# A change to a kernel

A Trainium2 kernel in raw Bass. Each change is traced through the code before it is run; then its result is given, and at the end why.

## The inputs

From the reference program:

~~~python
kernel_name = 'mk_recurrent_d1_jaxref_r8_f1a464'
_drawn_inputs = setup_inputs
def setup_inputs(seed: int=0):
    np.random.seed(seed)
    _w = jnp.asarray
    def _L0_attn_setup():
        import jax, jax.numpy as jnp
        import numpy as np
        HIDDEN = 256
        HEADS = 16
        HEAD_DIM = HIDDEN // HEADS
        NEG = -10000000000.0
        key = jax.random.key(seed)
        k1, k2, k3 = jax.random.split(key, 3)
        x = jax.random.normal(k1, (2, 256, HIDDEN), dtype=jnp.float32)
        w_qkv = jax.random.normal(k2, (HIDDEN, 3 * HIDDEN), dtype=jnp.float32) / np.sqrt(HIDDEN)
        w_out = jax.random.normal(k3, (HIDDEN, HIDDEN), dtype=jnp.float32) / np.sqrt(HIDDEN)
        return {'x': x, 'w_qkv': w_qkv, 'w_out': w_out}
    _L0_attn_in = _L0_attn_setup()
    def _L0_ffn_setup():
        import jax, jax.numpy as jnp
        import numpy as np
        N_BLOCKS = 6
        DIM = 256
        HIDDEN = 4 * DIM
        LN_EPS = 1e-05
        W_SCALE = 0.02
        def _block(x, w1, b1, w2, b2):
            h = jax.nn.gelu(jnp.einsum('bsd,hd->bsh', x, w1) + b1, approximate=False)
            return jnp.einsum('bsh,dh->bsd', h, w2) + b2 + x
        def _layernorm(x, g, b):
            mu = jnp.mean(x, axis=-1, keepdims=True)
            var = jnp.mean(jnp.square(x - mu), axis=-1, keepdims=True)
            return (x - mu) * jax.lax.rsqrt(var + LN_EPS) * g + b
        key = jax.random.key(seed)
        ks = jax.random.split(key, 4)
        x = jax.random.normal(ks[0], (4, 256, DIM), dtype=jnp.float32)
        W1 = jax.random.normal(ks[1], (N_BLOCKS, HIDDEN, DIM), dtype=jnp.float32) * W_SCALE
        B1 = jnp.zeros((N_BLOCKS, HIDDEN), dtype=jnp.float32)
        W2 = jax.random.normal(ks[2], (N_BLOCKS, DIM, HIDDEN), dtype=jnp.float32) * W_SCALE
        B2 = jnp.zeros((N_BLOCKS, DIM), dtype=jnp.float32)
        LN_G = jnp.ones((N_BLOCKS - 1, DIM), dtype=jnp.float32)
        LN_B = jnp.zeros((N_BLOCKS - 1, DIM), dtype=jnp.float32)
        return {'x': x, 'W1': W1, 'B1': B1, 'W2': W2, 'B2': B2, 'LN_G': LN_G, 'LN_B': LN_B}
    _L0_ffn_in = _L0_ffn_setup()
    _d = {'L0_attn_x': _L0_attn_in['x'], 'L0_attn_w_qkv': _L0_attn_in['w_qkv'], 'L0_attn_w_out': _L0_attn_in['w_out'], 'L0_ffn_W1': _L0_ffn_in['W1'], 'L0_ffn_B1': _L0_ffn_in['B1'], 'L0_ffn_W2': _L0_ffn_in['W2'], 'L0_ffn_B2': _L0_ffn_in['B2'], 'L0_ffn_LN_G': _L0_ffn_in['LN_G'], 'L0_ffn_LN_B': _L0_ffn_in['LN_B']}
    _x0 = _d['L0_attn_x']
    _d['L0_attn_x'] = jax.random.normal(jax.random.fold_in(jax.random.key(seed), 1), (4, 1024, 256), dtype=_x0.dtype)
    del _x0
    return _d
def setup_inputs(seed=0):
    import zlib
    import numpy as np
    out = dict(_drawn_inputs(seed))
    spreads = {'L0_ffn_B1': (0.0, 0.8),
     'L0_ffn_B2': (0.0, 0.363),
     'L0_ffn_LN_G': (1.0, 0.568),
     'L0_ffn_LN_B': (0.0, 0.443)}
    factors = {}
    for name, (base, spread) in spreads.items():
        noise = np.random.default_rng([zlib.crc32(name.encode()), seed]).standard_normal(out[name].shape)
        drawn = base * np.exp(spread * noise) if base else spread * noise
        out[name] = jnp.asarray(drawn.astype(out[name].dtype))
    for name, factor in factors.items():
        out[name] = (out[name] * factor).astype(out[name].dtype)
    return out
~~~

## The kernel

This version passes the check below. Parts that the changes do not touch are left out, as marked.

~~~python
from contextlib import ExitStack
import concourse.bass as bass
from concourse import mybir
F32 = mybir.dt.float32
F32R = mybir.dt.float32r
BF16 = mybir.dt.bfloat16
ALU = mybir.AluOpType
ACT = mybir.ActivationFunctionType
AX_X = mybir.AxisListType.X
P = 128
BATCH, SEQ, DIM = 4, 1024, 256
TOK = BATCH * SEQ
HEADS, HD = 16, 16
HALVES = DIM // P
GT = 512
TILES = GT // P
# ... lines 17 to 19 left out
HID = 4 * DIM
CH = HID // P
EPS = 1e-5
HG = 4
QT = SEQ // P
BANK = 512
# ... lines 26 to 31 left out
N_GROUPS = BATCH * HG
AHEAD = 10
LOADS = 4
RELOADS = 3
FLAT = 2 * HG * SEQ // P
PAIR_BUFS = 3
# ... lines 38 to 47 left out
def max_pieces():
    pieces = []
    for qt in range(QT):
        for half in range(1 + qt // HG):
# ... lines 52 to 59 left out
def lay_out_stacks(sp, scratch, ones, n, laid):
    bt, hg = divmod(n, HG)
    for to, src, order in ((scratch["sq"], scratch["q"], (0, 0, 1)), (scratch["sk"], scratch["k"], (0, 1, 0))):
        for side in range(2):
            first = HG * HD * hg + PAIR * HD * side
# ... lines 65 to 67 left out
    for name, first, rows in (("sk", STACK, SPARE), ("sq", STACK, SPARE), ("sk", SIDE + STACK, PARTS)):
        to = scratch[name][n, first:first + rows, :, :].rearrange("a c (t q) -> a (c t) q", q=P)
        sp.dma_start(to, ones[0:rows].broadcast_to([rows, PAIR * QT, P])).then_inc(laid, 16)
# ... lines 71 to 86 left out
def augment(nc, pool, keep, n):
    bt, hg = divmod(n, HG)
    pool.wait_ge(keep["v_loaded"][bt % 2], 16 * (bt // 2 + 1))
    values = keep["vb"][(AHEAD + bt) % 2][:, :, HG * HD * hg:HG * HD * (hg + 1)].rearrange("p t (h d) -> p t h d", d=HD)
    nc.gpsimd.tensor_copy(keep["va"][n % 2][:, :, :, 0:HD], values).then_inc(keep["v_ready"], 1)
class MaxSearch:
    def __init__(s, nc, b, scratch, keep):
# ... lines 94 to 98 left out
        s.mx = [b.sb(f"x_mx{u}", [P, 2, HG, QT]) for u in range(2)]
        s.nm = b.sb("x_nm", [P, PARTS, HG * QT])
        s.nmt = b.sb("x_nmt", [PARTS * HG * QT, P])
        s.loaded = [b.sem(f"x_loaded{u}") for u in range(2)]
        s.done, s.maxed = b.sem("x_done"), b.sem("x_maxed")
        s.chain, s.nm_ready, s.stored = b.sem("x_chain"), b.sem("x_nm_ready"), b.sem("x_stored")
        s.visits = []
        for m in range(N_GROUPS):
            for p in range(NP):
                s.visits.append((m, p))
                if m and p == TURN_AFTER:
                    s.visits.append((m - 1, NP))
        s.visits.append((N_GROUPS - 1, NP))
        s.at = {visit: i for i, visit in enumerate(s.visits)}
# ... lines 113 to 126 left out
    def store(s, sp, m):
        sp.wait_ge(s.maxed, 2 * s.at[m, NP] + 2)
        for part in range(PARTS):
            for side in range(2):
                first = part * HG * QT + side * PAIR * QT
                row = SIDE * side + STACK + part
                to = s.scratch["sq"][m, row:row + 1, :, :].rearrange("a c (t q) -> a (c t) q", q=P)
                sp.dma_start(to, s.nmt[first:first + PAIR * QT, :]).then_inc(s.stored, 16)
    def pe_visit(s, pe, s_ps, v, whole):
        m, p = s.visits[v]
        if p == NP:
            pe.wait_ge(s.nm_ready, m + 1)
            pe.wait_ge(s.maxed, 2 * v)
            s.nc.tensor.transpose(s_ps[0:PARTS * HG * QT, 0, 0:P], s.nm[:].rearrange("p a m -> p (a m)"), s.ident[:]).then_inc(s.done, 1)
# ... lines 141 to 143 left out
        qt, half, first, columns, keys = PIECES[p]
        for c in range(columns):
            for side in range(2):
                if c == 0 and v:
                    pe.wait_ge(s.maxed, 2 * v - 1 + side)
                rows = slice(0, P) if whole else slice(SIDE * side, SIDE * side + STACK)
                i = s.nc.tensor.matmul(s_ps[:, side, c * keys:(c + 1) * keys], s.of_side(m, side)[rows, first + c, qt * P:(qt + 1) * P],
                                       s.k[m % 2][rows, first + c, half * BANK:half * BANK + keys], start=True, stop=True)
        i.then_inc(s.done, 1)
    def dve_visit(s, dve, s_ps, v):
        m, p = s.visits[v]
        dve.wait_ge(s.done, v + 1)
        if p == NP:
            if m:
                dve.wait_ge(s.stored, STORES * m)
            s.nc.vector.tensor_copy(s.nmt[:], s_ps[0:PARTS * HG * QT, 0, 0:P]).then_inc(s.maxed, 2)
            return
        qt, half, first, columns, keys = PIECES[p]
        mx = s.mx[m % 2]
        if qt // HG != half:
            s.nc.vector.reduce_max(mx[:, half, first::PAIR, qt], s_ps[:, :, 0:keys], AX_X).then_inc(s.maxed, 2)
        else:
            for side in range(2):
                for c in range(columns):
                    h = PAIR * side + first + c
                    i = s.nc.vector.tensor_tensor_reduce(s.unused[:, v % 2, side, c * keys:(c + 1) * keys], s_ps[:, side, c * keys:(c + 1) * keys],
                                                         s.causal[:, BANK - keys:BANK], 1.0, NEG, ALU.add, ALU.max, mx[:, half, h:h + 1, qt])
                i.then_inc(s.maxed, 1)
        if m and p < 3:
            s.dve_negate(dve, m - 1, p)
    def dve_negate(s, dve, m, step):
        mx, nc = s.mx[m % 2], s.nc
        flat = mx[:, 0, :, :].rearrange("p h t -> p (h t)")
        if step == 0:
            dve.wait_ge(s.maxed, 2 * s.at[m, NP - 1] + 2)
            nc.vector.tensor_tensor(mx[:, 0, :, QT // 2:QT], mx[:, 0, :, QT // 2:QT], mx[:, 1, :, QT // 2:QT], ALU.max).then_inc(s.chain, 1)
        elif step == 1:
            dve.wait_ge(s.chain, 2 * m + 1)
            nc.vector.tensor_scalar(s.nm[:, 0, :].bitcast(F32R), flat, -1.0, None, ALU.mult).then_inc(s.chain, 1)
        else:
            dve.wait_ge(s.chain, 2 * m + 2)
            nc.vector.scalar_tensor_tensor(s.nm[:, 1, :].bitcast(F32R), flat, -1.0, s.nm[:, 0, :], ALU.mult, ALU.subtract).then_inc(s.nm_ready, 1)
# ... lines 186 to 189 left out
def split_piece(nc, dve, keep, par, g, high, high_count):
# ... lines 191 to 194 left out
    nc.vector.tensor_copy(w2h[:, g, :], raw2).then_inc(high, 1)
    dve.wait_ge(high, high_count)
# ... lines 197 to 204 left out
def project(nc, x, wqkv, w1t, w2t, scratch, keep):
    xres, ident = keep["xres"], keep["ident"]
    with ExitStack() as ctx:
        b = Bufs(nc, ctx)
        w_raw = b.sb("p_w_raw", [P, HALVES, 3 * DIM])
        wh, wl = (keep[n][1][:, :, 0:3 * DIM] for n in ("w1h", "w1l"))
        gth = [b.sb(f"p_gth{u}", [P, HALVES, GT], F32R) for u in range(2)]
        gtl = [b.sb(f"p_gtl{u}", [P, HALVES, GT], F32R) for u in range(2)]
        part = [[part_tile(keep, u, m) for m in range(4)] for u in range(2)]
        vout = [b.sb(f"p_vout{u}", [P, TILES, DIM]) for u in range(2)]
# ... lines 215 to 218 left out
        tr_ps = b.ps("p_tr_ps", [P, HALVES, GT])
        qk_ps = [b.ps(f"p_qk_ps{m}", [P, GT]) for m in range(4)]
        v_ps = b.ps("p_v_ps", [P, TILES, DIM])
# ... lines 222 to 224 left out
        rstd_ready, normed = b.sem("p_rstd_ready"), b.sem("p_normed")
# ... lines 226 to 235 left out
        def _(sp):
            xg = x.rearrange("(g j p) d -> g p j d", p=P, j=TILES)
            def load_x(g):
                sp.dma_start(xres[:, TILES * g:TILES * (g + 1), :], xg[g]).then_inc(x_loaded[g], 16)
# ... lines 240 to 281 left out
        def _(dve):
            def statistics(g):
                u = g % 2
                dve.wait_ge(x_loaded[g], 16)
                for j in range(TILES):
                    i = nc.vector.bn_stats(stats[u][:, j, :], xres[:, TILES * g + j, :])
# ... lines 288 to 294 left out
            def norm(g):
                u = g % 2
                dve.wait_ge(rstd_ready, g + 1)
                for j in range(TILES):
                    i = nc.vector.tensor_scalar(xres[:, TILES * g + j, :], xres[:, TILES * g + j, :], mv[u][:, j, 0:1],
                                                rstd[u][:, j:j + 1], ALU.subtract, ALU.mult)
                i.then_inc(normed, 1)
            def low(g):
# ... lines 303 to 306 left out
            def split_low(g, m):
                to = part[g % 2][m]
                dve.wait_ge(part0_done, 4 * g + m + 1)
                nc.vector.scalar_tensor_tensor(to[:, 1, :], qk_ps[m][:], 0.25 if m < 2 else 1.0,
                                               to[:, 0, :].bitcast(F32), ALU.mult, ALU.subtract).then_inc(part1_done, 1)
# ... lines 312 to 315 left out
            low(0)
# ... lines 317 to 319 left out
            for g in range(GROUPS):
# ... lines 321 to 326 left out
                if g + 1 < GROUPS:
                    low(g + 1)
# ... lines 329 to 333 left out
        def _(act):
            def high(g):
# ... lines 336 to 345 left out
            high(0)
            for g in range(GROUPS):
                part0(g, 0)
                part0(g, 1)
                if g + 1 < GROUPS:
                    high(g + 1)
# ... lines 352 to 358 left out
        def _(pe):
            pe.wait_ge(ident_ready, 2)
            def transpose(g):
                pe.wait_ge(normed, g + 1)
                if g:
                    pe.wait_ge(low_done, g)
                for c in range(HALVES):
                    for j in range(TILES):
                        i = nc.tensor.transpose(tr_ps[:, c, j * P:(j + 1) * P], xres[:, TILES * g + j, c * P:(c + 1) * P], ident[:])
# ... lines 368 to 370 left out
            for g in range(GROUPS):
                u = g % 2
                pe.wait_ge(low_done, g + 1)
                for m in range(4):
# ... lines 375 to 379 left out
                    for c in range(HALVES):
                        for w, t in ((wh, gth), (wh, gtl), (wl, gth)):
                            i = nc.tensor.matmul(qk_ps[m][:], w[:, c, cols], t[u][:, c, :],
                                                 start=(c == 0 and w is wh and t is gth),
                                                 stop=(c == HALVES - 1 and w is wl))
# ... lines 385 to 387 left out
                for j in range(TILES):
                    for c in range(HALVES):
                        for t, w in ((gth, wh), (gth, wl), (gtl, wh)):
                            first = c == 0 and t is gth and w is wh
                            i = nc.tensor.matmul(v_ps[:, j, :], t[u][:, c, j * P:(j + 1) * P],
                                                 w[:, c, 2 * DIM:3 * DIM], start=(first and j % 2 == 0),
                                                 stop=(c == HALVES - 1 and t is gtl), skip_group_check=True)
                i.then_inc(v_done, 1)
def mlp(nc, w1t, w2t, b1, b2, ln_g, ln_b, scratch, keep, search):
    xres, ident = keep["xres"], keep["ident"]
# ... lines 398 to 403 left out
    with ExitStack() as ctx:
        b = Bufs(nc, ctx)
        b1s = [b.sb(f"m_b1s{u}", [P, CH]) for u in range(2)]
        b2s = [b.sb(f"m_b2s{u}", [P, 1, DIM]) for u in range(2)]
        lng = [b.sb(f"m_lng{u}", [P, 1, DIM]) for u in range(2)]
        lnb = [b.sb(f"m_lnb{u}", [P, 1, DIM]) for u in range(2)]
        xth = [b.sb(f"m_xth{u}", [P, HALVES, GT], F32R) for u in range(2)]
        xtl = [b.sb(f"m_xtl{u}", [P, HALVES, GT], F32R) for u in range(2)]
# ... lines 412 to 419 left out
        y_ps = b.ps("m_y_ps", [P, TILES, DIM])
        tr_ps = b.ps("m_tr_ps", [P, HALVES, GT])
        s_ps = b.ps("m_s_ps", [P, 2, BANK])
# ... lines 423 to 433 left out
        VISITS = search.at[AHEAD, 0]
        FROM = 3
        AT = {}
        for v in range(VISITS):
            n = 6 * (SLOTS - FROM) * v // VISITS
            AT.setdefault(CH * (FROM + n // 6) + 1 + n % 6, []).append(v)
        SLOT_OF = {v: n // CH for n, visits in AT.items() for v in visits}
# ... lines 441 to 443 left out
        def _(sp):
            def load_bias(i):
                sp.dma_start(b1s[i % 2][:], b1[i]).then_inc(bias_loaded[i % 2], 16)
                sp.dma_start(b2s[i % 2][:, 0, :], b2[i:i + 1, :].broadcast_to([P, DIM])).then_inc(bias_loaded[i % 2], 16)
            def load_ln(i):
                sp.dma_start(lng[i % 2][:, 0, :], ln_g[i:i + 1, :].broadcast_to([P, DIM])).then_inc(ln_loaded[i % 2], 16)
                sp.dma_start(lnb[i % 2][:, 0, :], ln_b[i:i + 1, :].broadcast_to([P, DIM])).then_inc(ln_loaded[i % 2], 16)
# ... lines 451 to 455 left out
            for t in range(SLOTS + 1):
# ... lines 457 to 468 left out
                if t == 1:
                    sp.wait_ge(keep["laid"], 3 * LAYING * 16)
                    sp.wait_ge(cleared, 6)
                    for m in range(2):
                        search.load(sp, m)
                if t + 2 == N_GROUPS - HG:
                    for m in range(4):
                        sp.wait_ge(keep["part_stored"][1][m], 16 * PAIRS)
                if t + 2 < N_GROUPS:
                    lay_out_stacks(sp, scratch, keep["ones"], t + 2, keep["laid"])
                if t == N_GROUPS:
                    sp.wait_ge(keep["laid"], N_GROUPS * LAYING * 16)
                for m in range(N_GROUPS):
                    if SLOT_OF.get(search.at[m, NP]) == t - 1:
                        search.store(sp, m)
                    if SLOT_OF.get(search.at[m, NP - 1]) == t - 1:
                        sp.wait_ge(keep["laid"], (min(t + 2, N_GROUPS - 1) + 1) * LAYING * 16)
                        search.load(sp, m + 2)
                        if m == AHEAD - 2:
                            load_values(sp, scratch, keep, 0)
                if t == LAST + 2:
                    sp.wait_ge(w2_done, 2 * CH * LAST)
                    for n in range(2):
                        sp.wait_ge(search.stored, STORES * (n + 1))
# ... lines 493 to 496 left out
        def _(pool):
# ... lines 498 to 500 left out
            for stack in (*search.q, *search.apart, *search.k):
                nc.gpsimd.memset(stack.bitcast(F32), 0.0).then_inc(cleared, 1)
            for t in range(SLOTS):
                i, g = divmod(t, GROUPS)
                xx = xres[:, TILES * g:TILES * (g + 1), :]
# ... lines 506 to 508 left out
                nc.gpsimd.tensor_tensor(xx, xx, b2s[i % 2][:].broadcast_to([P, TILES, DIM]), ALU.add).then_inc(b2_added, 1)
# ... lines 510 to 515 left out
        def _(act):
            act.preload_act_table(ACT.Gelu)
            def high(t):
                act.wait_ge(transposed, t + 1)
                nc.scalar.activation(xth[t % 2][:], tr_ps[:], ACT.Copy).then_inc(xth_done, 1)
            def half_tanh(t):
# ... lines 522 to 526 left out
                xx = xres[:, TILES * (t % GROUPS):TILES * (t % GROUPS) + TILES, :]
                nc.scalar.activation(keep["tanh"], xx, ACT.Tanh, scale=0.5).then_inc(tanh_done, 1)
            high(0)
            for n in range(CHUNKS):
# ... lines 531 to 541 left out
                if k == 3 and t + 1 < SLOTS:
                    high(t + 1)
# ... lines 544 to 546 left out
        def _(dve):
# ... lines 548 to 550 left out
            def add_y(t, half):
                dve.wait_ge(w2_done, 2 * (CH * t + CH - 1) + 1 + half)
                xx = xres[:, TILES * (t % GROUPS) + 2 * half:TILES * (t % GROUPS) + 2 * half + 2, :]
                nc.vector.tensor_tensor(xx, y_ps[:, 2 * half:2 * half + 2, :], xx, ALU.add).then_inc(y_added, 1)
            def epilogue(t, k):
                xx = xres[:, TILES * (t % GROUPS):TILES * (t % GROUPS) + TILES, :]
# ... lines 557 to 559 left out
                if t >= NORMED:
                    if k == 5:
                        dve.wait_ge(tanh_done, t - LAST + 1)
                        nc.vector.scalar_tensor_tensor(xx, keep["tanh"], 1.0, xx, ALU.add, ALU.mult).then_inc(gated, 1)
# ... lines 564 to 569 left out
                elif k == 3:
# ... lines 571 to 574 left out
                elif k == 4:
                    dve.wait_ge(mean_done, t + 1)
                    nc.vector.tensor_scalar(var[:], mv[:, :, 1], EPS, None, ALU.add).then_inc(var_ready, 1)
                elif k == 5:
# ... lines 579 to 581 left out
                    for j in range(TILES):
                        i = nc.vector.scalar_tensor_tensor(xx[:, j, :], xx[:, j, :], mv[:, j, 0:1], lng[par][:, 0, :], ALU.subtract, ALU.mult)
                    i.then_inc(scaled, 1)
                elif k == 6:
# ... lines 586 to 588 left out
                    for j in range(TILES):
                        i = nc.vector.scalar_tensor_tensor(xx[:, j, :], xx[:, j, :], rstd[:, j:j + 1], lnb[par][:, 0, :], ALU.mult, ALU.add)
                    i.then_inc(x_ready, 1)
            low_x(0)
            for n in range(CHUNKS):
# ... lines 594 to 606 left out
                for v in AT.get(n, ()):
                    search.dve_visit(dve, s_ps, v)
            epilogue(SLOTS - 1, 0)
        @block.tensor
        def _(pe):
            def turn(t):
# ... lines 613 to 617 left out
                for c in range(HALVES):
                    for j in range(TILES):
                        i = nc.tensor.transpose(tr_ps[:, c, j * P:(j + 1) * P], xres[:, TILES * g + j, c * P:(c + 1) * P], ident[:])
                i.then_inc(transposed, 1)
            def up(n):
# ... lines 623 to 630 left out
                for c in range(HALVES):
                    for w, x in ((w1h, xth), (w1h, xtl), (w1l, xth)):
                        m = nc.tensor.matmul(h_ps[n % 2][:], w[i % 2][:, c, k * P:(k + 1) * P], x[t % 2][:, c, :],
                                             start=(c == 0 and w is w1h and x is xth), stop=(c == HALVES - 1 and w is w1l))
                m.then_inc(w1_done, 1)
            def down(n):
# ... lines 637 to 639 left out
                for j in range(TILES):
                    if k == 0 and t and j % 2 == 0:
                        pe.wait_ge(y_added, 2 * t - 1 + j // 2)
                    for h, w in ((hidh, w2h), (hidh, w2l), (hidl, w2h)):
                        m = nc.tensor.matmul(y_ps[:, j, :], h[n % 4][:, j * P:(j + 1) * P], w[par][:, k, :],
                                             start=(k == 0 and j % 2 == 0 and h is hidh and w is w2h),
                                             stop=(k == CH - 1 and h is hidl), skip_group_check=True)
# ... lines 647 to 649 left out
            for n in range(CHUNKS + 2):
# ... lines 651 to 654 left out
                if n >= 2:
                    down(n - 2)
                for v in AT.get(n, ()):
                    search.pe_visit(pe, s_ps, v, True)
def attention_steps():
    def part(kt, col=0):
        half = kt // HG
        return half, kt, P * kt, BANK * (half + 1), col
    def far(kt):
        return 1, kt, BANK, 2 * BANK, 0
    return [[part(0)], [part(1), part(3, BANK - P)], [far(0)], [part(2), part(6, BANK // 2)],
            [far(1)], [far(2)], [far(3)], [part(4)], [part(5), part(7, BANK - P)]]
STEPS = attention_steps()
NS = len(STEPS)
FOURS = 3
NU = 2 * NS
LAST_STEP = [FOURS, NS - 1]
DIAGONALS = [[col for half, kt, lo, _, col in parts if P * kt == lo] for parts in STEPS]
SELECTS = sum(len(d) for d in DIAGONALS)
LAST_KEYS = (2, 7)
BUFS = 3
LATE = 2
# ... lines 677 to 706 stand in the diff
LAST_HALF_AT = copied_at(N_GROUPS - 1, 0) + 4
LAST_CHUNK_AT = copied_at(N_GROUPS - 1, 1) + 3
END = max(TILES_AT) + 5
def attend(nc, x, wout, out, scratch, keep, search):
    xres = keep["xres"]
# ... lines 712 to 718 stand in the diff
        va = keep["va"]
        prob = [b.sb(f"a_prob{u}", [P, HG, BANK]) for u in range(BUFS)]
        oout = [b.sb(f"a_oout{u}", [P, SEQ]) for u in range(2)]
        num = [b.sb(f"a_num{u}", [P, SEQ]) for u in range(2)]
        flat, den = b.sb("a_flat", [P, FLAT]), b.sb("a_den", [P, SEQ])
        onh = [b.sb(f"a_onh{half}", [P, HALVES, BANK], F32R) for half in range(2)]
        onl = [b.sb(f"a_onl{half}", [P, HALVES, BANK], F32R) for half in range(2)]
        wo_raw = b.sb("a_wo_raw", [P, HALVES, DIM])
        woh, wol = b.sb("a_woh", [P, HALVES, DIM], F32R), b.sb("a_wol", [P, HALVES, DIM], F32R)
        xt = [b.sb(f"a_xt{c}", [P, 2, DIM]) for c in range(PAIR_BUFS)]
        res = [b.sb(f"a_res{c}", [P, 2, DIM]) for c in range(PAIR_BUFS)]
        tanh = den[:].rearrange("p (t n) -> p t n", n=DIM)
        st_ps = [b.ps(f"a_st_ps{u}", [P, 2, BANK]) for u in range(2)]
        s_ps = b.ps("a_s_ps", [P, 2, BANK])
        o_ps = [b.ps(f"a_o_ps{u}", [P, BANK]) for u in range(2)]
        st_done, exp_done, masked, av_done = b.sem("a_st_done"), b.sem("a_exp_done"), b.sem("a_masked"), b.sem("a_av_done")
        o_copied = b.sem("a_o_copied")
        o_stored = [b.sem(f"a_o_stored{u}") for u in range(2)]
        num_loaded, flat_loaded, inv_stored, inv_loaded = b.sem("a_num_loaded"), b.sem("a_flat_loaded"), b.sem("a_inv_stored"), b.sem("a_inv_loaded")
        last_loaded, last_inverted, chunk_high = [b.sem(f"a_last_loaded{half}") for half in range(2)], b.sem("a_last_inverted"), b.sem("a_chunk_high")
        inverted, divided, high_done, normed = b.sem("a_inverted"), b.sem("a_divided"), b.sem("a_high_done"), b.sem("a_normed")
        wo_loaded, wo_high, wo_split = b.sem("a_wo_loaded"), b.sem("a_wo_high"), b.sem("a_wo_split")
        tanh_done, gated = b.sem("a_tanh_done"), b.sem("a_gated")
# ... lines 742 to 747 stand in the diff
            def rows_of(n, first, columns):
                heads = scratch["o"][n - 1:n + 1, :, columns].rearrange("g (j r) n -> (g j) r n", r=2 * HD)
                return heads[:, first:first + HD, :]
            def store_outputs(n, columns):
                sp.dma_start(scratch["o"][n, :, columns], oout[n % 2][:, columns]).then_inc(o_stored[n % 2], 16)
            def gather(n):
                pair = n // 2
                for u in range(2):
                    sp.wait_ge(o_stored[u], 16 * (pair + 1))
                if pair:
                    sp.wait_ge(inv_stored, 16 * pair)
                sp.dma_start(flat[:], rows_of(n, HD, slice(0, SEQ))[:, 0, :].rearrange("h (c t) -> h c t", t=FLAT)).then_inc(flat_loaded, 16)
                if pair >= 2:
                    sp.wait_ge(normed, 2 * (pair - 1))
                sp.dma_start(num[pair % 2][:], rows_of(n, 0, slice(0, SEQ))).then_inc(num_loaded, 16)
            def keep_inverse(n):
                sp.wait_ge(inverted, n // 2 + 1)
                sp.dma_start(scratch["inv"][n // 2].rearrange("h (c t) -> (h c) t", t=FLAT), flat[:]).then_inc(inv_stored, 16)
            def spread(n):
                pair = n // 2
                sp.wait_ge(inv_stored, 16 * (pair + 1))
                if pair:
# ... lines 770 to 772 left out
                sp.dma_start(den[:], scratch["inv"][pair].rearrange("h (o n) -> h o n", o=1).broadcast_to([2 * HG, HD, SEQ])).then_inc(inv_loaded, 16)
            def load_last(half):
                columns = slice(BANK * half, BANK * (half + 1))
                sp.wait_ge(o_stored[0], 16 * (N_GROUPS // 2))
                sp.wait_ge(o_stored[1], 16 * (N_GROUPS // 2 + half))
                if half == 0:
                    sp.wait_ge(normed, NORMED)
                sp.dma_start(den[:, columns], rows_of(N_GROUPS - 1, HD, columns)).then_inc(last_loaded[half], 16)
                sp.dma_start(num[1][:, columns], rows_of(N_GROUPS - 1, 0, columns)).then_inc(last_loaded[half], 16)
# ... lines 782 to 786 left out
            def store(p):
                c = p % PAIR_BUFS
                sp.wait_ge(added, 2 * p + 2)
                sp.dma_start(out[2 * P * p:2 * P * (p + 1), :].rearrange("(t p) d -> p t d", p=P), res[c][:]).then_inc(stored[c], 16)
# ... lines 791 to 795 left out
            for at in range(END):
                n, step = divmod(at, NS)
                for v in AT.get(at - 1, ()):
                    m, p = search.visits[v]
                    if p == NP:
                        search.store(sp, m)
                    if p == NP - 1 and m + 2 < N_GROUPS:
                        searched.append(m + 2)
                if step in (FOURS, NS - 2) and searched:
                    search.load(sp, searched.pop(0))
                if step in (0, 1) and n and n + 1 < N_GROUPS:
                    loaded = keep["qk_loaded"][(n + 1) % 2]
                    if step == 0:
                        sp.wait_ge(st_done, NU * n)
                        reload_k(sp, scratch, ks[(n + 1) % 2], n + 1, loaded)
                    else:
                        sp.wait_ge(search.stored, STORES * (n + 2))
                        reload_q(sp, scratch, qs[(n + 1) % 2], n + 1, loaded)
                if step == 3 and n:
                    bt = n // HG + 1
                    if n % HG == 0 and 2 <= bt < BATCH:
                        sp.wait_ge(keep["v_ready"], n)
                        load_values(sp, scratch, keep, bt)
                for n, stage in STAGES_AT.get(at, ()):
                    if stage == "store":
                        sp.wait_ge(o_copied, 2 * n + 2)
                        store_outputs(n, slice(0, SEQ))
                    elif stage == "gather":
                        gather(n)
                    elif stage == "keep":
                        keep_inverse(n)
                    elif stage == "spread":
                        spread(n)
                    elif stage[0] == "store":
                        sp.wait_ge(o_copied, 2 * n + stage[1] + 1)
# ... lines 831 to 838 stand in the diff
            for c in range(PAIR_BUFS):
                sp.wait_ge(stored[c], 16 * len(range(c, N_TILES // 2, PAIR_BUFS)))
        @block.gpsimd
        def _(pool):
            def high(n, half):
                columns = slice(BANK * half, BANK * (half + 1))
                pool.wait_ge(divided, n // 2 * 2 + half + 1)
                if n >= HG:
                    pool.wait_ge(proj_done, QT * (n // HG - 1) + TILES * (half + 1))
                nc.gpsimd.tensor_copy(onh[half][:, n % HG // 2, :], num[n // 2 % 2][:, columns]).then_inc(high_done, 1)
            for at in range(END):
                n, step = divmod(at, NS)
                for i, col in enumerate(DIAGONALS[step] if at < ALL else ()):
                    if i == 0:
                        pool.wait_ge(exp_done, NU * n + 2 * step + 2)
                    diag = prob[at % BUFS][:, :, col:col + P]
                    nc.gpsimd.affine_select(out=diag, in_=diag, compare_op=ALU.is_ge, fill=0.0, base=0,
                                            pattern=[[0, HG], [1, P]], channel_multiplier=-1).then_inc(masked, 1)
                if step == 5 and n and n + 1 < N_GROUPS:
                    pool.wait_ge(av_done, NS * n)
                    augment(nc, pool, keep, n + 1)
                for n, stage in STAGES_AT.get(at, ()):
                    if stage[0] == "high":
# ... lines 862 to 868 stand in the diff
                    nc.gpsimd.tensor_tensor(res[c][:, t, :], res[c][:, t, :], xt[c][:, t, :], ALU.add).then_inc(added, 1)
        @block.scalar
        def _(act):
            act.preload_act_table(ACT.Exp)
            for at in range(ALL):
                n, step = divmod(at, NS)
                for u in range(2):
                    act.wait_ge(st_done, NU * n + 2 * step + u + 1)
                    if u == 0 and at >= BUFS:
                        act.wait_ge(av_done, at - BUFS + 1)
                    by_side = prob[at % BUFS][:].rearrange("p (s c) n -> p s c n", s=2)
                    if step == FOURS:
                        to, scores = by_side[:, :, :, BANK // 2 * u:BANK // 2 * (u + 1)], st_ps[u][:].rearrange("p s (c n) -> p s c n", c=PAIR)
                    else:
                        to, scores = by_side[:, :, u, :], st_ps[u][:]
                    nc.scalar.activation(to, scores, ACT.Exp).then_inc(exp_done, 1)
                if at == GATE_AT:
                    nc.scalar.activation(tanh, xres[:, N_TILES - TILES:N_TILES, :], ACT.Tanh, scale=0.5).then_inc(tanh_done, 1)
            act.wait_ge(proj_done, N_TILES - QT)
            for c in range(TILES):
                act.wait_ge(divided, NORMED + c + 2)
                nc.scalar.activation(onh[1][:, 1, P * c:P * (c + 1)], num[1][:, BANK + P * c:BANK + P * (c + 1)], ACT.Copy).then_inc(chunk_high, 1)
        @block.vector
        def _(dve):
            def copy_o(n, half):
                dve.wait_ge(av_done, NS * n + LAST_STEP[half] + 1)
                if n >= 2:
                    dve.wait_ge(o_stored[n % 2], 16 * (n // 2))
                nc.vector.tensor_copy(oout[n % 2][:, BANK * half:BANK * (half + 1)], o_ps[half][:]).then_inc(o_copied, 1)
            def invert(n):
                dve.wait_ge(flat_loaded, 16 * (n // 2 + 1))
                nc.vector.reciprocal(flat[:], flat[:]).then_inc(inverted, 1)
            def divide(n, half):
                columns = slice(BANK * half, BANK * (half + 1))
                values = num[n // 2 % 2][:, columns]
                dve.wait_ge(num_loaded, 16 * (n // 2 + 1))
                dve.wait_ge(inv_loaded, 16 * (n // 2 + 1))
                nc.vector.tensor_tensor(values, values, den[:, columns], ALU.mult).then_inc(divided, 1)
            def low(n, half):
                columns, fh = slice(BANK * half, BANK * (half + 1)), n % HG // 2
                dve.wait_ge(high_done, n // 2 * 2 + half + 1)
                nc.vector.tensor_tensor(onl[half][:, fh, :], num[n // 2 % 2][:, columns], onh[half][:, fh, :].bitcast(F32), ALU.subtract).then_inc(normed, 1)
            def invert_last(half, columns, nth):
                dve.wait_ge(last_loaded[half], 32)
                nc.vector.reciprocal(den[:, columns], den[:, columns]).then_inc(last_inverted, 1)
            def divide_last(columns, nth):
                dve.wait_ge(last_inverted, nth)
                nc.vector.tensor_tensor(num[1][:, columns], num[1][:, columns], den[:, columns], ALU.mult).then_inc(divided, 1)
            def low_chunk(c):
                dve.wait_ge(chunk_high, c + 1)
                nc.vector.tensor_tensor(onl[1][:, 1, P * c:P * (c + 1)], num[1][:, BANK + P * c:BANK + P * (c + 1)],
                                        onh[1][:, 1, P * c:P * (c + 1)].bitcast(F32), ALU.subtract).then_inc(normed, 1)
            def mix(i):
                c, t = i // 2 % PAIR_BUFS, i % 2
                dve.wait_ge(proj_done, i + 1)
                if i // 2 >= PAIR_BUFS:
# ... lines 925 to 931 stand in the diff
                    if v == VISITS[-2]:
                        for step in range(3):
                            search.dve_negate(dve, N_GROUPS - 1, step)
                for half in range(2):
                    n, left = divmod(at - LATE - LAST_STEP[half], NS)
                    if left == 0 and 0 <= n < N_GROUPS:
                        copy_o(n, half)
                for n, stage in STAGES_AT.get(at, ()):
                    if stage == "invert":
                        invert(n)
                    if stage[0] == "divide":
                        divide(n, stage[1])
                    if stage[0] == "low":
                        low(n, stage[1])
                if at == LAST_HALF_AT:
                    invert_last(0, slice(0, BANK), 1)
                    divide_last(slice(0, BANK), 1)
                if at == LAST_HALF_AT + 1:
                    low(N_GROUPS - 1, 0)
                c = at - LAST_CHUNK_AT
                if 0 <= c < TILES:
                    invert_last(1, slice(BANK + P * c, BANK + P * (c + 1)), c + 2)
                if 1 <= c <= TILES:
# ... lines 955 to 962 stand in the diff
                if at == GATE_AT + 1:
                    dve.wait_ge(wo_high, 1)
                    nc.vector.tensor_tensor(wol[:], wo_raw[:], woh[:].bitcast(F32), ALU.subtract).then_inc(wo_split, 1)
                if at == GATE_AT + 2:
                    last = xres[:, N_TILES - TILES:N_TILES, :]
                    dve.wait_ge(tanh_done, 1)
                    nc.vector.scalar_tensor_tensor(last, tanh, 1.0, last, ALU.add, ALU.mult).then_inc(gated, 1)
        @block.tensor
        def _(pe):
            def scores(n, step, u):
                U = NU * n + 2 * step + u
                if U == NU * n:
                    pe.wait_ge(keep["qk_loaded"][n % 2], 16 * (LOADS + RELOADS * (n // 2)))
                if U >= 2:
                    pe.wait_ge(exp_done, U - 1)
                four = step == FOURS
                for _, kt, lo, hi, col in STEPS[step][u:u + 1] if four else STEPS[step]:
                    for c in range(PAIR) if four else (u,):
                        for side in range(2):
                            rows = slice(SIDE * side, SIDE * side + ROWS)
                            first = BANK // 2 * c if four else col
                            i = nc.tensor.matmul(st_ps[u][:, side, first:first + hi - lo], ks[n % 2][rows, c, kt * P:(kt + 1) * P],
                                                 qs[n % 2][rows, c, lo:hi], start=True, stop=True)
                i.then_inc(st_done, 1)
            def values(at):
                n, step = divmod(at, NS)
                if DIAGONALS[step]:
                    pe.wait_ge(masked, SELECTS * n + sum(len(d) for d in DIAGONALS[:step + 1]))
                else:
                    pe.wait_ge(exp_done, NU * n + 2 * step + 2)
                if step == 0:
                    pe.wait_ge(keep["v_ready"], n + 1)
# ... lines 995 to 1028 stand in the diff
                if 0 <= at - LATE < ALL:
# ... lines 1030 to 1039 stand in the diff
        "k": nc.dram_tensor("k_parts", [DIM, PARTS, TOK], F32, kind="Internal").ap(),
        "v": nc.dram_tensor("values", [BATCH, P, QT, DIM], F32, kind="Internal").ap(),
        "sq": nc.dram_tensor("q_stacks", [N_GROUPS, P, PAIR, SEQ], F32, kind="Internal").ap(),
        "sk": nc.dram_tensor("k_stacks", [N_GROUPS, P, PAIR, SEQ], F32, kind="Internal").ap(),
        "o": nc.dram_tensor("outputs", [N_GROUPS, P, SEQ], F32, kind="Internal").ap(),
        "inv": nc.dram_tensor("inverses", [N_GROUPS // 2, 2 * HG, SEQ], F32, kind="Internal").ap(),
    }
    with ExitStack() as ctx:
        b = Bufs(nc, ctx)
        apart = [b.sb(f"apart{u}", [P, PAIR * SEQ], F32R) for u in range(2)]
        shared = [b.sb(f"shared{n}", [P, HALVES * HID], F32R) for n in range(4)]
        keep = {
            "ident": b.sb("ident", [P, P]), "mhalf": b.sb("mhalf", [P, TILES]), "causal": b.sb("causal", [P, BANK]),
            "ones": b.sb("ones", [SPARE, 1, P]),
            "sq": shared[0:2], "sk": shared[2:4],
            "mq": [b.sb(f"mq{u}", [P, PAIR * SEQ], F32R) for u in range(2)],
            "mk": [b.sb(f"mk{u}", [P, PAIR * SEQ], F32R) for u in range(2)],
            "vb": [v[:].rearrange("p (t n) -> p t n", n=DIM).bitcast(F32) for v in apart],
            "va": [b.sb(f"va{u}", [P, QT, HG, 2 * HD]) for u in range(2)],
            "xres": b.sb("xres", [P, TOK // P, DIM]),
            "qk_loaded": [b.sem(f"qk_loaded{u}") for u in range(2)], "ones_loaded": b.sem("ones_loaded"),
            "v_loaded": [b.sem(f"v_loaded{u}") for u in range(2)], "laid": b.sem("laid"), "v_ready": b.sem("v_ready"),
            "part_stored": [[b.sem(f"part_stored{u}{m}") for m in range(4)] for u in range(2)],
        }
        search = MaxSearch(nc, b, scratch, keep)
        with ExitStack() as inner:
            b = Bufs(nc, inner)
            keep |= {
                "w1h": [shared[0][:].rearrange("p (c n) -> p c n", c=HALVES), b.sb("w1h1", [P, HALVES, HID], F32R)],
                "w1l": [shared[1][:].rearrange("p (c n) -> p c n", c=HALVES), b.sb("w1l1", [P, HALVES, HID], F32R)],
                "w2h": [shared[2][:].rearrange("p (c n) -> p c n", c=CH), b.sb("w2h1", [P, CH, DIM], F32R)],
                "w2l": [shared[3][:].rearrange("p (c n) -> p c n", c=CH), b.sb("w2l1", [P, CH, DIM], F32R)],
            }
            raw = b.sb("raw", [P, TILES, DIM])
            keep |= {
                "tanh": raw[:],
                "raw1": [raw[:, u, :].rearrange("p (c n) -> p c n", c=HALVES) for u in range(2)],
# ... lines 1077 to 1079 left out
            search.apart = stack_views(apart)
            mlp(nc, w1t, w2t, b1, b2, ln_g, ln_b, scratch, keep, search)
        attend(nc, x, wout, out, scratch, keep, search)
def kernel(L0_attn_x, L0_attn_w_qkv, L0_attn_w_out, L0_ffn_W1, L0_ffn_B1, L0_ffn_W2, L0_ffn_B2, L0_ffn_LN_G, L0_ffn_LN_B):
# ... lines 1084 to 1087 left out
    arrays = {
        "x": np.asarray(L0_attn_x).reshape(TOK, DIM),
# ... lines 1090 to 1098 left out
    arrays = {k: np.ascontiguousarray(v) for k, v in arrays.items()}
    args = [nc.dram_tensor(k, v.shape, mybir.dt.from_np(v.dtype), kind="ExternalInput").ap() for k, v in arrays.items()]
    out = nc.dram_tensor("out", [TOK, DIM], F32, kind="ExternalOutput").ap()
    gated_block(nc, *args, out)
    r = run_bass_kernel_spmd(nc, [arrays], core_ids=[0])
    return r.results[0]["out"].reshape(BATCH, SEQ, DIM)
~~~

## The check

Each version is built for the chip and then run in the instruction-level simulator with its race detector on. The run must end, and the outputs must be finite and agree with the reference within bounds. A version can fail by a data race, a semaphore race, a deadlock, NaN or inf, wrong values, a read of memory that it has not written, or a refusal by the build. The simulator fills memory that was never written with NaN and refuses most reads of bytes that still belong to an earlier tile. The race detector takes semaphore waits and drains, with what follows from them, as order. Queue order serves between TensorE's matmuls and transposes, except in the row-tile case below; on another engine it does not order a compute instruction's write after an earlier compute instruction's read, whatever the distance. It also counts as data races, when nothing orders them, two engines on one PSUM bank and 32-partition quadrant, reads included; two matmuls from different row tiles of one tiling mode into one bank and quadrant; and two Pool instructions in which different Q7 cores both read or both write the same 16 partitions, the cores being counted from each operand's start partition. A wait on an engine's compute instruction covers its earlier compute instructions. Most reads of SBUF or PSUM bytes last written under another tensor's name are refused, padding included.

## Change 1, to the kernel above

~~~diff
--- before.py
+++ after.py
@@ -677,30 +677,35 @@
 ALL = NS * N_GROUPS
 N_TILES = TOK // P
 GATE_AT = 2 * NS
-PAIR_DELAYS = {"gather": 4, "invert": 8, "keep": 9, "spread": 11,
-               ("divide", 0): 15, ("high", 0): 15, ("low", 0): 17, ("divide", 1): 18, ("high", 1): 18, ("low", 1): 20}
-NEAR_DELAYS = {"gather": 3, "invert": 5, "keep": 6, "spread": 7,
-               ("divide", 0): 10, ("high", 0): 10, ("low", 0): 11, ("divide", 1): 11, ("high", 1): 11, ("low", 1): 13}
+FIRST_DELAYS = {"gather": 3, "invert": 6, "keep": 7, "spread": 8, ("divide", 0): 11, ("high", 0): 11, ("low", 0): 12}
+PAIR_DELAYS = FIRST_DELAYS | {("divide", 1): 24, ("high", 1): 28, ("low", 1): 29}
+NEAR_DELAYS = {N_GROUPS - 5: FIRST_DELAYS | {("divide", 1): 12, ("high", 1): 12, ("low", 1): 13},
+               N_GROUPS - 3: {"gather": 3, "invert": 5, "keep": 6, "spread": 7, ("divide", 0): 10, ("high", 0): 11, ("low", 0): 12,
+                              ("divide", 1): 11, ("high", 1): 15, ("low", 1): 16}}
+SEARCHED_BY = NS * (N_GROUPS - 2) - 2
 def copied_at(n, half):
     return NS * n + LAST_STEP[half] + LATE
 def output_schedule():
     stages, tiles = {}, {}
+    for i in range(N_TILES):
+        for c in range(HALVES):
+            if i < N_TILES - 2 * QT:
+                at = NS * (HG + 1 + i // 2) + LAST_STEP[0] + LATE + 2 + 2 * (i % 2) + c
+            elif i < N_TILES - QT:
+                at = SEARCHED_BY + 2 + 2 * (i - N_TILES + 2 * QT) + c
+            else:
+                at = copied_at(N_GROUPS - 1, 1) + 1 + i - N_TILES + QT
+            tiles.setdefault(at, []).append((i, c))
     for n in range(N_GROUPS - 1):
         at = copied_at(n, 1)
         stages.setdefault(at + 1, []).append((n, "store"))
         if n % 2:
-            for stage, delay in (NEAR_DELAYS if n == N_GROUPS - 3 else PAIR_DELAYS).items():
+            for stage, delay in NEAR_DELAYS.get(n, PAIR_DELAYS).items():
                 stages.setdefault(at + delay, []).append((n, stage))
-        if n % HG == HG - 1:
-            for half in range(2):
-                for j in range(TILES):
-                    tiles.setdefault(at + 19 + 8 * half + 2 * j, []).append(QT * (n // HG) + TILES * half + j)
     for half in range(2):
         at = copied_at(N_GROUPS - 1, half)
         stages.setdefault(at + 1, []).append((N_GROUPS - 1, ("store", half)))
         stages.setdefault(at + 2, []).append((N_GROUPS - 1, ("load", half)))
-        for j in range(TILES):
-            tiles.setdefault(at + (6 if half == 0 else 5) + j, []).append(N_TILES - QT + TILES * half + j)
     return stages, tiles
 STAGES_AT, TILES_AT = output_schedule()
 NORMED = N_GROUPS - 2
@@ -712,7 +717,7 @@
     VISITS = range(search.at[AHEAD, 0], len(search.visits))
     AT = {}
     for v in VISITS:
-        AT.setdefault((NS * (N_GROUPS - 2) - 2) * (v - VISITS[0]) // len(VISITS), []).append(v)
+        AT.setdefault(SEARCHED_BY * (v - VISITS[0]) // len(VISITS), []).append(v)
     with ExitStack() as ctx:
         b = Bufs(nc, ctx)
         qs, ks = stack_views(keep["sq"]), stack_views(keep["sk"])
@@ -742,6 +747,8 @@
         proj_done, mixed, added = b.sem("a_proj_done"), b.sem("a_mixed"), b.sem("a_added")
         x_loaded = [b.sem(f"a_x_loaded{c}") for c in range(PAIR_BUFS)]
         stored = [b.sem(f"a_stored{c}") for c in range(PAIR_BUFS)]
+        def tile_ps(i):
+            return o_ps[0][:, DIM * (i % 2):DIM * (i % 2 + 1)] if i < N_TILES - 2 * QT else s_ps[:, i % 2, 0:DIM]
         block = ctx.enter_context(nc.Block())
         @block.sync
         def _(sp):
@@ -831,8 +838,8 @@
                         store_outputs(n, slice(BANK * stage[1], BANK * (stage[1] + 1)))
                     elif stage[0] == "load":
                         load_last(stage[1])
-                for i in TILES_AT.get(at - 3, ()):
-                    if i % 2:
+                for i, c in TILES_AT.get(at - 3, ()):
+                    if i % 2 and c:
                         store(i // 2)
                         if i // 2 + PAIR_BUFS < N_TILES // 2:
                             load_x(i // 2 + PAIR_BUFS)
@@ -862,7 +869,9 @@
                         high(n, stage[1])
                 if at == LAST_HALF_AT:
                     high(N_GROUPS - 1, 0)
-                for i in TILES_AT.get(at - 1, ()):
+                for i, last in TILES_AT.get(at - 1, ()):
+                    if not last:
+                        continue
                     c, t = i // 2 % PAIR_BUFS, i % 2
                     pool.wait_ge(mixed, i + 1)
                     pool.wait_ge(x_loaded[c], 16 * (i // 2 // PAIR_BUFS + 1))
@@ -925,7 +934,7 @@
                     dve.wait_ge(stored[c], 16 * (i // 2 // PAIR_BUFS))
                 if i == N_TILES - TILES:
                     dve.wait_ge(gated, 1)
-                nc.vector.scalar_tensor_tensor(res[c][:, t, :], s_ps[:, i % 2, 0:DIM], 0.5, xres[:, i, :], ALU.mult, ALU.mult).then_inc(mixed, 1)
+                nc.vector.scalar_tensor_tensor(res[c][:, t, :], tile_ps(i), 0.5, xres[:, i, :], ALU.mult, ALU.mult).then_inc(mixed, 1)
             for at in range(END):
                 for v in AT.get(at, ()):
                     search.dve_visit(dve, s_ps, v)
@@ -955,8 +964,9 @@
                     low_chunk(c - 1)
                 if 0 <= c < TILES:
                     divide_last(slice(BANK + P * c, BANK + P * (c + 1)), c + 2)
-                for i in TILES_AT.get(at, ()):
-                    mix(i)
+                for i, c in TILES_AT.get(at, ()):
+                    if c:
+                        mix(i)
                 if at == GATE_AT:
                     dve.wait_ge(wo_loaded, 16)
                     nc.vector.tensor_copy(woh[:], wo_raw[:]).then_inc(wo_high, 1)
@@ -995,34 +1005,39 @@
                 for half, kt, lo, hi, col in STEPS[step]:
                     if kt == 0 and n:
                         pe.wait_ge(o_copied, 2 * n + half - 1)
+                        if half == 0 and HG + 1 < n <= HG + 1 + (N_TILES - 2 * QT) // 2:
+                            pe.wait_ge(mixed, 2 * (n - HG - 1))
                     last = LAST_KEYS[half]
                     for j in range(HG):
                         i = nc.tensor.matmul(o_ps[half][2 * HD * j:2 * HD * (j + 1), lo - BANK * half:hi - BANK * half], va[n % 2][:, kt, j, :],
                                              prob[at % BUFS][:, j, col:col + hi - lo], start=(kt == 0), stop=(kt == last), skip_group_check=True)
                 i.then_inc(av_done, 1)
-            def project_tile(i, seen):
+            def project_half(i, c):
                 half, j = i % QT // TILES, i % TILES
-                if j == 0 or i >= N_TILES - TILES:
-                    pe.wait_ge(normed, HG * (i // QT) + HG - 1 + half + (j if i >= N_TILES - TILES else 0))
-                if i == 0:
-                    pe.wait_ge(wo_split, 1)
-                pe.wait_ge(search.maxed, 2 * seen)
-                if i >= 2:
-                    pe.wait_ge(mixed, i - 1)
-                for c in range(HALVES):
-                    for t, w in ((onh, woh), (onh, wol), (onl, woh)):
-                        m = nc.tensor.matmul(s_ps[:, i % 2, 0:DIM], t[half][:, c, P * j:P * (j + 1)], w[:, c, :],
-                                             start=(c == 0 and t is onh and w is woh), stop=(c == HALVES - 1 and t is onl))
-                m.then_inc(proj_done, 1)
-            seen, projected = VISITS[0], 0
+                beside = i < N_TILES - 2 * QT
+                if c == 0:
+                    if j == 0 or i >= N_TILES - TILES:
+                        pe.wait_ge(normed, HG * (i // QT) + HG - 1 + half + (j if i >= N_TILES - TILES else 0))
+                    if i == 0:
+                        pe.wait_ge(wo_split, 1)
+                    if beside and i % 2 == 0:
+                        pe.wait_ge(o_copied, 2 * (HG + 1 + i // 2) + 1)
+                    if i == N_TILES - 2 * QT:
+                        pe.wait_ge(search.maxed, 2 * len(search.visits))
+                    if i >= 2:
+                        pe.wait_ge(mixed, i - 1)
+                for t, w in ((onh, woh), (onh, wol), (onl, woh)):
+                    m = nc.tensor.matmul(tile_ps(i), t[half][:, c, P * j:P * (j + 1)], w[:, c, :],
+                                         start=(c == 0 and t is onh and w is woh and not (beside and i % 2)),
+                                         stop=(c == HALVES - 1 and t is onl), skip_group_check=True)
+                if c:
+                    m.then_inc(proj_done, 1)
             for at in range(END):
                 n, step = divmod(at, NS)
                 if at < ALL:
                     scores(n, step, 0)
                 visits = AT.get(at, ())
                 for v in visits[0:1]:
-                    if projected:
-                        pe.wait_ge(mixed, projected)
                     search.pe_visit(pe, s_ps, v, False)
                 if at < ALL:
                     scores(n, step, 1)
@@ -1030,10 +1045,8 @@
                     values(at - LATE)
                 for v in visits[1:]:
                     search.pe_visit(pe, s_ps, v, False)
-                seen = visits[-1] + 1 if visits else seen
-                for i in TILES_AT.get(at, ()):
-                    project_tile(i, seen)
-                    projected = i + 1
+                for i, c in TILES_AT.get(at, ()):
+                    project_half(i, c)
 def gated_block(nc, x, wqkv, wout, w1t, b1, w2t, b2, ln_g, ln_b, out):
     scratch = {
         "q": nc.dram_tensor("q_parts", [DIM, PARTS, TOK], F32, kind="Internal").ap(),
~~~

### Trace

1. The diff, hunk by hunk:
 - Schedule: new delay tables and `SEARCHED_BY`. Tiles become `(i, c)` halves at new slots.
 - `AT` of `attend` uses `SEARCHED_BY`, with the same value as before.
 - `tile_ps(i)` puts tiles 0 to 15 in `o_ps[0]` and later tiles in `s_ps`.
 - Sync stores, pool adds and DVE mixes act only on the `c == 1` entry.
 - `mix` reads `tile_ps(i)`.
 - PE `values` gains a `mixed` wait. `project_tile` becomes `project_half` with new waits and start flags. The `mixed, projected` wait before a visit and the `seen` wait are removed.

2. Slots. NS = 9, ALL = 144, `SEARCHED_BY` = 9*14-2 = 124, `copied_at(n,0)` = 9n+5 and `copied_at(n,1)` = 9n+10.
 - Tiles 0-15 sit at 9(5+i//2)+7+2(i%2)+c: tile 0 at 52, 53; tile 1 at 54, 55; tile 2 at 61, 62; tile 15 at 117, 118.
 - Tiles 16-23 sit at 126 to 141, and tiles 24-31 at 146 to 153.
 - END is 158.

3. Are the count-based semaphores still incremented in the expected order?
 - Pair n=1 (base 19): low0 31, divide1 43, high1 47, low1 48.
 - Pair n=3 (base 37): spread 45, divide0 48, high0 48, low0 49, divide1 61, high1 65, low1 66.
 - Pair n=5 (base 55): spread 63, low0 67.
 - Pair n=9 (base 91): divide1 115, high1 119, low1 120.
 - Pair n=11 (base 109): spread 117, divide0 120, low0 121, low1 122.
 - Pair n=13 (base 127): divide0 137, divide1 138, high0 138, low0 139, high1 142, low1 143.
 
 No pair overtakes the one before, so `divided`, `high_done` and `normed` keep their meaning. The guard on `den` in `spread` lies in lines 770 to 772, which are left out.

4. Do the `normed` waits of tiles match the lows?
 - Tile 0 needs 3: slot 49 against 52. Tile 4 needs 4: 66 against 70.
 - Tile 8 needs 7: 85 against 88. Tile 12 needs 8: 102 against 106.
 - Tile 16 needs 11: 121 against 126. Tile 20 needs 12: 122 against 134.
 - Tile 24 needs 15: 145 against 146.
 
 All are satisfiable.

5. Could `high` overwrite operands still being projected, or wait for ever? It waits `proj_done`.
 - n=5 half 0 needs 4: tile 3 ends at 64, high at 66. Half 1 needs 8: 82 against 83.
 - n=9 half 0 needs 12: 100 against 102. Half 1 needs 16: 118 against 119.
 - n=13 needs 20: 133 against 138, then 24: 141 against 142.
 
 Every producer precedes its waiter. `onl` is covered through `high_done`, since the pool waited on `proj_done` first.

6. Sync at slot 142 runs `load_last(0)`, which waits `normed` 14, reached by low1 of n=13 at DVE slot 143. Could DVE, pool or PE need later sync work first? `mix(22)` and `mix(23)` need `stored[2]` at 48, from store(8) at sync slot 132. The pool add needs `load_x(11)`, issued in that same slot. No cycle forms.

7. Removed waits on `s_ps`. Tiles below 16 no longer use `s_ps`, so the visits need no `mixed` wait. Tile 16 waits `search.maxed, 2 * len(search.visits)`. Each visit gives 2 and the last lies at slot 123 at most, so the wait is met. Tiles 16 onward alternate between two banks, and tile i waits `mixed, i - 1`, which frees its own bank.

8. `o_ps[0]` against attention. For tile pair p, n = 5+p. The last half-0 value matmul of group n is step 3, at PE slot 9n+5. The even tile waits `o_copied, 2 * (HG + 1 + i // 2) + 1`, which is `copy_o(n, 0)`. Steps 5 to 8, run at slots 9n+7 to 9n+10, write half 1 only. Group n+1 starts half 0 at slot 9n+11 and waits `mixed, 2 * (n - HG - 1)`: group 6 needs 2 and group 13 needs 16. These two boundaries hold.

9. Accumulate bits in that bank. The even tile's first matmul has start=True and clears all 512 columns over four quadrants. The odd tile uses start=False on columns 256 to 511, whose bits are clear, so its first write overwrites. As the Trainium skill's PSUM page states, disjoint columns behind one clear are legal, so the values are right.

10. Bank sharing inside a tile pair. `o_ps[0][:, DIM * (i % 2):DIM * (i % 2 + 1)]` puts tiles 0 and 1 in one 2 KiB bank, all four quadrants. `mix(0)` is a DVE read of that bank, and it waits only `proj_done, 1`. What holds tile 1's first matmul back until that read ends? In `project_half(1, 0)`: j = 1, so no `normed` wait; i is not 0, so no `wo_split`; i is odd, so no `o_copied`; `if i >= 2` fails. It has no wait of its own. For tile 3 the wait is `mixed, 2`, while the read of tile 2 is increment 3, so the gap recurs.

11. Do other PE waits between slots 53 and 54 cover `mix(0)`?
 - `scores(6, 0, u)` waits `exp_done` and `qk_loaded`. ACT waits `st_done` and `av_done`; the reload was issued at slots 45 and 46.
 - `values(52)` waits `masked`, from pool work at slot 52. The pool waits for `mixed` 1 only at slot 54.
 - The slot-54 visit waits `maxed` of the visit before it. DVE performs that in slot 53 ahead of `mix(0)`, because visits open each DVE slot. A wait on it does not cover a later instruction.
 
 A second visit in slot 54 would wait on a DVE visit issued after `mix(0)` and close the gap.

12. How many visits fall in a slot? Lines 52 to 59 are left out, but the users fix bounds. There are 12 (qt, half) combinations, and each has at most two pieces since keys carry no offset and PAIR columns are covered. So NP is at most 24, giving 6*24+7 = 151 visits over 124 slots. With two-column pieces for 128 and 256 keys it is 20, giving 127. At 127, slot 54 holds only k = 56. Even at 151 only 27 slots have two, spread about one in four or five, so they cannot cover all of 54, 63, 72, 81, 90, 99, 108, 117. Some pair stays exposed.

13. Severity. The Trainium skill's PSUM page says a TensorE write and a VectorE read in one bank and quadrant collide even at disjoint columns, and asks for semaphores by bank and quadrant. The check counts this as a data race. The second half (c=1, slot 55) is covered by the slot-55 visit; c=0 is not.

14. Weighing. Slot order, counts, accumulate bits and the handover to attention hold, and no deadlock appears. The forecast fault is the missing order between the DVE read of the even tile and the PE write of the odd tile in the `o_ps[0]` bank, first met at tiles 0 and 1: a PSUM bank conflict reported as a data race.

Verdict before the run: it fails with a data race (chance of passing: 8 in 100).

### Result

The version failed with a data race.

~~~text
PsumBankConflict: PSUM bank conflict (core 0): PE WRITE(a_o_ps0) and the earlier DVE READ(a_o_ps0) both use PSUM bank 6, partitions 0-31, and nothing orders them: the earlier instruction is DVE instruction #2541 and engine PE is only synchronized with DVE instructions through #2540.
Prior Instruction I-18049 : DVE TensorScalarPtr wait:S[a_proj_done]>=1 out=[dt.float32@a_res0_set:[[512, 128], [1, 256]]] in=[dt.float32@a_o_ps0_set:[[512, 128], [1, 256]], 0.5, dt.float32@xres_set:[[8192, 128], [1, 256]]] op0=AluOpType.mult reverse0=False op1=AluOpType.mult reverse1=False apply_transpose=False is_tensor_scalar_addr=False is_scalar_tensor_tensor=True is_tensor_tensor_scan=False negate_second_output=False  update:S[a_mixed]++1
Current Instruction I-19550 :  PE Matmult out=[dt.float32@a_o_ps0_set+256:[[512, 128], [1, 256]]] in=[dt.float32r@a_woh_set:[[512, 128], [1, 256]], dt.float32r@a_onh0_set+128:[[1024, 128], [1, 128]]] start_tensor_calc=False stop_tensor_calc=False tile_size=(128, 128) tile_position=(0, 0) 
~~~

## Trying a fix

Step 10 found it: DVE #2541, waiting `a_proj_done` 1, is `mix(0)`; the PE write at `a_o_ps0` +256 with `onh0` +128 is `project_half(1, 0)`. PE knows DVE only through #2540. Each odd tile in `o_ps[0]` must await its even tile's `mixed`.

~~~diff
--- before.py
+++ after.py
@@ -1025,6 +1025,6 @@
                     if i == N_TILES - 2 * QT:
                         pe.wait_ge(search.maxed, 2 * len(search.visits))
-                    if i >= 2:
-                        pe.wait_ge(mixed, i - 1)
+                    if i:
+                        pe.wait_ge(mixed, i if beside and i % 2 else i - 1)
                 for t, w in ((onh, woh), (onh, wol), (onl, woh)):
                     m = nc.tensor.matmul(tile_ps(i), t[half][:, c, P * j:P * (j + 1)], w[:, c, :],
~~~

Tile 1 now waits `mixed` 1, tile 3 waits 3, up to tile 15 with 15, so each even tile's read ends before the odd tile writes. The even tile's mix stands one PE slot earlier and needs only its own `proj_done` and older stores, so no cycle is expected. Tiles from 16 keep their wait. The remaining risk is a fault hidden until now, in the retimed stages or in the left-out `den` guard of `spread`. Chance of passing: 87 in 100.

The patched version passed the check.

The run confirms the order and, with `start=False` kept, the values; the patched version was not run on a chip. The patch cures the fault: PE now waits for the even tile's read before the odd tile writes. It gives up the overlap of that read with the odd tile's first half, while the schedule and the use of `o_ps[0]` remain. From tile 16 on, neighbouring tiles use different banks, so no other place needs mending.

## Why change 1 failed

The deciding rule is in the check and on the Trainium skill's PSUM page: two engines may not use one bank and quadrant at once, even at disjoint columns. Before the change, `s_ps[:, i % 2, 0:DIM]` gave neighbouring tiles different banks, so `mixed, i - 1` sufficed. On a chip an overlap raises `PSUM_COLLISION` and can corrupt the read, so harm is possible (not run).

The trace in hindsight. The forecast was right. Step 10 decided it, and step 11 showed that the waits between slots 53 and 54 stop short of `mix(0)`.

Step 12 leaned on left-out lines for the piece count. Its figures recount to 6\*20+7 = 127 and 6\*24+7 = 151, and either total leaves one visit in slot 54. The result settles that doubt for tiles 0 and 1.

To carry over. When a change moves double-buffered matmul outputs from separate PSUM banks into two halves of one bank, check that each write is ordered against the other half's read by another engine wherever the two share a quadrant, not only against the last read of its own columns.
